# A change to a kernel

A Trainium2 kernel in raw Bass. Each change is traced through the code before it is run; then its result is given, and at the end why.

## The inputs

From the reference program:

~~~python
kernel_name = 'mk_pixart_seq_d4_seqx_r8_2be6e0'
~~~

The reference program's inputs, by name, type and shape:

~~~text
x: float32 [8, 56, 128]
ctx_1024: float32 [8, 1500, 128]
cond_1024: float32 [8, 128]
L0_xcond_Wq: float32 [128, 128]
L0_xcond_bq: float32 [128]
L0_xcond_Wkv: float32 [128, 256]
L0_xcond_bkv: float32 [256]
L0_xcond_Wp: float32 [128, 128]
L0_xcond_bp: float32 [128]
L0_xcond_Wss_q: float32 [128, 256]
L0_xcond_bss_q: float32 [256]
L0_xcond_Wss_kv: float32 [128, 256]
L0_xcond_bss_kv: float32 [256]
L1_xcond_ln_gamma: float32 [128]
L1_xcond_ln_beta: float32 [128]
L1_xcond_Wq: float32 [128, 128]
L1_xcond_Wk: float32 [128, 128]
L1_xcond_Wv: float32 [128, 128]
L1_xcond_router_W: float32 [384, 3]
L1_xcond_router_b: float32 [3]
L1_xcond_e_w1: float32 [3, 384, 256]
L1_xcond_e_b1: float32 [3, 256]
L1_xcond_e_w2: float32 [3, 256, 128]
L1_xcond_e_b2: float32 [3, 128]
L1_xcond_gate_w1: float32 [384, 128]
L1_xcond_gate_b1: float32 [128]
L1_xcond_gate_w2: float32 [128, 128]
L1_xcond_gate_b2: float32 [128]
L1_xcond_out_w: float32 [128, 128]
L1_xcond_out_b: float32 [128]
L2_xcond_W_mod: float32 [128, 768]
L2_xcond_b_mod: float32 [768]
L2_xcond_W_qkv: float32 [128, 384]
L2_xcond_b_qkv: float32 [384]
L2_xcond_W_proj: float32 [128, 128]
L2_xcond_b_proj: float32 [128]
L2_xcond_W_qc: float32 [128, 128]
L2_xcond_b_qc: float32 [128]
L2_xcond_W_kvc: float32 [128, 256]
L2_xcond_b_kvc: float32 [256]
L2_xcond_W_cproj: float32 [128, 128]
L2_xcond_b_cproj: float32 [128]
L2_xcond_W_mlp1: float32 [128, 512]
L2_xcond_b_mlp1: float32 [512]
L2_xcond_W_mlp2: float32 [512, 128]
L2_xcond_b_mlp2: float32 [128]
L3_xcond_adaln_w: float32 [128, 768]
L3_xcond_adaln_b: float32 [768]
L3_xcond_qkv_w: float32 [128, 384]
L3_xcond_qkv_b: float32 [384]
L3_xcond_sa_proj_w: float32 [128, 128]
L3_xcond_sa_proj_b: float32 [128]
L3_xcond_q_w: float32 [128, 128]
L3_xcond_q_b: float32 [128]
L3_xcond_kv_w: float32 [128, 256]
L3_xcond_kv_b: float32 [256]
L3_xcond_ca_proj_w: float32 [128, 128]
L3_xcond_ca_proj_b: float32 [128]
L3_xcond_fc1_w: float32 [128, 512]
L3_xcond_fc1_b: float32 [512]
L3_xcond_fc2_w: float32 [512, 128]
L3_xcond_fc2_b: float32 [128]
~~~

## The kernel

This version passes the check below. Parts that the changes do not touch are left out, as marked.

~~~python
from contextlib import ExitStack
import concourse.bass as bass
import numpy as np
from concourse import mybir
F32 = mybir.dt.float32
F32R = mybir.dt.float32r
BF16 = mybir.dt.bfloat16
ALU = mybir.AluOpType
ACT = mybir.ActivationFunctionType
AX = mybir.AxisListType
B, LQ, D = 8, 56, 128
S = 1500
NH, HD = 16, 8
NT = B * LQ
NC = 12
CK = S // NC
KB = 500
NJ = S // KB
CJ = KB // CK
HQ = NH * LQ
HALF = HQ // 2
NG = HQ // 128
GROUPS = [(3 * g, 3) for g in range(4)] + [(12, 2), (14, 2)]
PAIRS = NH // 2
SLOTS = [(0, 0), (0, 1), (0, 2), (1, 0), (1, 1), (2, 0)]
SHIFT_ROW = 16 * len(SLOTS)
OW = HD + 1
GW = 32
ONE = 24
MLP = 4 * D
E_N = 3
RING = 3
WEIGHTS = [
# ... lines 34 to 43 left out
for _name, _blocks, _cols in WEIGHTS:
    if _name == "L3_qkv_w":
        W_L3 = _w
        _w = 0
    W_AT[_name] = (_w + (W_AT["L1_Wq"][0] if _name.startswith("L3") and _name != "L3_adaln_w" else 0), _cols)
    _w += _blocks * _cols
L3_COLS = _w
MODS = [("L0.scale_q", "L0_Wss_q", "L0_bss_q", 0), ("L0.scale_kv", "L0_Wss_kv", "L0_bss_kv", 0),
# ... lines 52 to 58 left out
SCALES = 6
MOD = {m[0]: n for n, m in enumerate(MODS)}
VECTORS = [
# ... lines 62 to 71 left out
    V_AT[_name] = _v
    _v += _cols
V_AT["router_b"] = _v
V_COLS = _v + E_N
ANCHORED = [*[("L1_router_W", e, "router_b", e) for e in range(E_N)], ("L1_gate_w1", 0, "L1_gate_b1", 0),
            *[("L1_e_w1", (e, r), "L1_e_b1", 2 * e + r) for e in range(E_N) for r in range(2)]]
C_ID, C_HEAD = 0, 128
C_COLS = 128 + NH
HEAD_OF = [2 * (p % PAIRS) + p // 64 for p in range(D)]
FEATURE_AT = [HD * HEAD_OF[p] + (p // PAIRS) % HD for p in range(D)]
HEADED = {"L0_Wq": 1, "L0_bq": 1, "L0_Wkv": 1, "L0_bkv": 1, "L2_W_qkv": 2, "L2_b_qkv": 2, "L2_W_qc": 1, "L2_b_qc": 1,
          "L2_W_kvc": 1, "L2_b_kvc": 1, "L3_qkv_w": 2, "L3_qkv_b": 2, "L3_q_w": 1, "L3_q_b": 1, "L3_kv_w": 1,
          "L3_kv_b": 1}
GELU_IN = 0.7978845608028654
GELU_CUBE = 0.044715
REPLICA = 16 * len(SLOTS)
QB = 2 * LQ
TOK = NT // 4
KEPT = 5
CONSTS = 4
BUFFERS = 8
class Ticks:
    def __init__(self, sem, names):
        assert len(set(names)) == len(names), [n for n in names if names.count(n) > 1]
        self.sem, self.names, self.at = sem, names, 0
    def done(self, ins, name):
        assert self.names[self.at] == name, (self.names[self.at], name)
        self.at += 1
        return ins.then_inc(self.sem, 1)
    def after(self, name):
        return self.names.index(name) + 1
class Periods:
    def __init__(self, sem, steps):
        self.sem, self.names, self.leads = sem, [n for n, _ in steps], [d for _, d in steps]
        assert len(set(self.names)) == len(self.names)
        self.at = 0
    def start(self, eng, batches):
        self.has = {d: batches.get(d) is not None for d in (-1, 0, 1, 2)}
        self.at = 0
        if not any(self.has[d] for d in self.leads):
            self.at = len(self.names)
    def done(self, ins, name):
        i = self.names.index(name)
        assert i >= self.at, name
        step = i + 1 - self.at
        assert self.has[self.leads[i]] and not any(self.has[d] for d in self.leads[self.at:i]), name
        self.at = i + 1
        if not any(self.has[d] for d in self.leads[i + 1:]):
            step += len(self.names) - i - 1
            self.at = len(self.names)
        return ins.then_inc(self.sem, step)
    def end(self):
        assert self.at in (0, len(self.names)), (self.at, self.names)
    def place(self, name, d):
        i = self.names.index(name)
        return (d + max(self.leads) - self.leads[i]) * len(self.names) + i + 1
    def after(self, name, n):
        return n * len(self.names) + self.place(name, 0)
def wait_steps(eng, n, *steps):
    last = {}
    for plan, name, d in steps:
        last[plan] = max(last.get(plan, -9999), plan.place(name, d))
    for plan, at in last.items():
        eng.wait_ge(plan.sem, n * len(plan.names) + at)
def periods(eng, body):
    body(None, (0, 0, 0))
    with eng.Fori(0, (B - 2) // 2) as j:
        body((2 * j, 0, j), (2 * j + 1, 1, j))
        body((2 * j + 1, 1, j), (2 * j + 2, 0, j + 1))
    body((B - 2, 0, (B - 2) // 2), (B - 1, 1, (B - 2) // 2))
    body((B - 1, 1, (B - 2) // 2), None)
def later_periods(body, eng):
    body(None, None, (0, 0, 0), (1, 1, 0))
    body(None, (0, 0, 0), (1, 1, 0), (2, 0, 1))
    with eng.Fori(0, (B - 4) // 2) as j:
        body((2 * j, 0, j), (2 * j + 1, 1, j), (2 * j + 2, 0, j + 1), (2 * j + 3, 1, j + 1))
        body((2 * j + 1, 1, j), (2 * j + 2, 0, j + 1), (2 * j + 3, 1, j + 1), (2 * j + 4, 0, j + 2))
    h = B // 2
    body((B - 4, 0, h - 2), (B - 3, 1, h - 2), (B - 2, 0, h - 1), (B - 1, 1, h - 1))
    body((B - 3, 1, h - 2), (B - 2, 0, h - 1), (B - 1, 1, h - 1), None)
    body((B - 2, 0, h - 1), (B - 1, 1, h - 1), None, None)
    body((B - 1, 1, h - 1), None, None, None)
def pixart_program(nc, ctx_nat, ctx_T, x_T, cond_T, weights, vectors, consts, out):
    ctx = ExitStack()
    with ctx:
        def sb(name, shape, dt=F32):
            return ctx.enter_context(nc.sbuf_tensor(name, shape, dt))
        def pb(name, shape):
            return ctx.enter_context(nc.psum_tensor(name, shape, F32))
        def sem(name):
            return ctx.enter_context(nc.semaphore(name))
        w_sb = sb("w_sb", [D, W_L3])
        vec_sb = sb("vec_sb", [D, V_COLS])
        vec_half = sb("vec_half", [D, V_COLS])
        const_sb = sb("const_sb", [D, C_COLS])
        cond_sb = sb("cond_sb", [D, B])
        cond_t = sb("cond_t", [D, B])
        cond_silu = sb("cond_silu", [D, B])
        mod_sb = sb("mod_sb", [D, len(MODS), B])
        mean_mat = sb("mean_mat", [D, D])
        nat_sb = sb("nat_sb", [D, 2, NC, D])
        ctx_mv = sb("ctx_mv", [CK, B, NC, 2])
        mv_now = sb("mv_now", [CK, NC, 2])
        bn_tmp = sb("bn_tmp", [CK, NC, 6])
        norm_all = sb("norm_all", [CK, B, 3, NC])
        norm_now = sb("norm_now", [CK, 2, NC])
        hat_sb = sb("hat_sb", [CK, NC, D])
        ctxT_sb = sb("ctxT_sb", [D, S])
        key_sb = sb("key_sb", [D, S])
        part_sb = sb("part_sb", [D, 3, S], BF16)
        qpart_sb = sb("qpart_sb", [D, 3, B, 2, LQ], BF16)
        kstack = sb("kstack", [D, 2, PAIRS, S], BF16)
        qstack = sb("qstack", [D, PAIRS * B * QB + 16], BF16)
        own_val = sb("own_val", [LQ, B, NH, OW])
        own_max = sb("own_max", [D, PAIRS, B])
        own_maxb = sb("own_maxb", [D, PAIRS, B], BF16)
        own_maxparts = sb("own_maxparts", [D, 2, PAIRS, B])
        own_shift = sb("own_shift", [D, QB], BF16)
        own_rec = sb("own_rec", [LQ, 2, NH])
        own_out = sb("own_out", [LQ, 2, D])
        val_sb = sb("val_sb", [CK, 2, NC, len(GROUPS) * GW])
        prob_sb = sb("prob_sb", [D, 2, HQ])
        max_sb = sb("max_sb", [D, PAIRS, NJ])
        max1 = sb("max1", [D, PAIRS])
        maxb = sb("maxb", [D, PAIRS], BF16)
        maxparts = sb("maxparts", [D, PAIRS, 2])
        o_sb = sb("o_sb", [D, 5 * LQ])
        osum_r = sb("osum_r", [LQ, NH])
        on_sb = sb("on_sb", [LQ, D])
        xslice = sb("xslice", [D, 2, LQ])
        tok = sb("tok", [D, 11, NT])
        s_max = sb("s_max", [LQ, 2, 1])
        s_sum = sb("s_sum", [LQ, 2, 1])
        s_rec = sb("s_rec", [LQ, 1])
        sum_rep = sb("sum_rep", [D, LQ])
        anchors = sb("anchors", [D, len(ANCHORED), B])
        score_ps = pb("score_ps", [D, 2, 2, 512])
        oacc_ps = pb("oacc_ps", [D, 512])
        ring_ps = pb("ring_ps", [D, RING, 512])
        def w(name, block=0, lo=0, n=None):
            at, cols = W_AT[name]
            at += block * cols + lo
            return w_sb[:, at:at + (n or cols - lo)]
        def vec(name, j=0, half=False):
            at = V_AT[name] + j
            return (vec_half if half else vec_sb)[:, at:at + 1]
        part_flat = part_sb[:, :, :].rearrange("p a k -> p (a k)").bitcast(F32)
        def T(i):
            if i < 11:
                return tok[:, i, :]
            return part_flat[:, (i - 11) * NT:(i - 10) * NT]
        def scratch(i):
            return (key_sb[:, :] if i < 3 else prob_flat)[:, (i % 3) * NT:(i % 3 + 1) * NT]
        prob_flat = prob_sb[:, :, :].rearrange("p a k -> p (a k)")
        kpart_sb = prob_flat[:, 0:3 * NT // 2].bitcast(BF16).rearrange("p (a k) -> p a k", a=3)
        qsplit_sb = prob_flat[:, 3 * NT // 2:3 * NT].bitcast(BF16).rearrange("p (a k) -> p a k", a=3)
        def queries(p, n, cols=QB):
            return qstack[:, bass.ds((p * B + n) * QB, cols)]
        def by_batch(ap):
            return ap.rearrange("p (b q) -> p b q", q=LQ)
        def mod(name):
            return mod_sb[:, MOD[name], :].unsqueeze(2).broadcast_to([D, B, LQ])
        ident = const_sb[:, C_ID:C_ID + 128]
        x_t, xc_t, xh_t, q_t, k_t, o_t = (T(i) for i in range(6))
        eps_sb = sb("eps_sb", [D, 2])
        tok_var = sb("tok_var", [TOK, 4])
        tok_rstd = sb("tok_rstd", [TOK, 4])
        minus_half = sb("minus_half", [TOK, 4])
        consts_ready = sem("constants_ready")
        settled = sem("settled")
        ev_t = T(6)
        logit = (q_t, k_t, o_t)
        hidden = [T(9), T(10), T(11), T(13), scratch(0), scratch(1)]
        curve = [T(8), T(14), scratch(2), scratch(3), scratch(4), scratch(5)]
        def settle(eng):
            eng.sem_inc(settled, 1)
        def stack_queries(sp, ready, stacked):
            for part in range(3):
                ready(sp, part)
                for slot, (_, qpart) in enumerate(SLOTS):
                    if qpart == part:
                        sp.dma_start(qstack[16 * slot:16 * slot + 16, 0:PAIRS * B * QB]
                                     .rearrange("r (p k) -> r p k", p=PAIRS),
                                     qpart_sb[:, part, :, :, :].rearrange("r b e q -> r (b e q)"))\
                            .then_inc(stacked, 16)
        def stack_keys(sp, src, part, u, cols, stacked):
            for slot, (kpart, _) in enumerate(SLOTS):
                if kpart == part:
                    sp.dma_start(kstack[16 * slot:16 * slot + 16, u, :, cols], src[:, part, cols])\
                        .then_inc(stacked, 16)
        class Heads:
            def __init__(self, tag, wkey, wval, bkey, bval, hat, modulated=False):
                self.tag, self.wkey, self.wval, self.bkey, self.bval = tag, wkey, wval, bkey, bval
                self.hat, self.modulated = hat, modulated
                J = range(NJ)
                mm = [f"M{j}.{p}" for p in range(PAIRS) for j in J]
                self.mm = mm
                T3 = [f"T{j}" for j in J] if hat else []
                if hat:
                    beside = {1: ["OT"], 2: ["OTT"], 3: [*T3, *mm[0:2]], 4: ["K0", *mm[2:5]], 5: mm[5:8],
                              6: ["K1", *mm[8:10]], 7: mm[10:13], 8: ["K2", *mm[13:15]], 9: mm[15:18], 10: mm[18:21],
                              11: mm[21:24]}
                else:
                    beside = {1: ["K0", "OT"], 2: ["OTT"], 3: ["K1", *mm[0:2]], 4: mm[2:5], 5: ["K2", *mm[5:8]],
                              6: mm[8:11], 7: mm[11:14], 8: mm[14:16], 9: mm[16:19], 10: mm[19:21], 11: mm[21:24]}
                pe = []
                for c in range(NC):
                    more = beside.get(c, [])
                    pe += [f"S{c}", *more[:-1]] + ([f"PV{c - 1}"] if c else []) + more[-1:]
                pe += [f"PV{NC - 1}", "V0", "V1", "MTa", "MTb", "V2"]
                act = []
                for c in range(NC):
                    act += [f"E{c}", *(T3 if c == 3 else [])]
                    for j in J:
                        if f"K{j}" in beside.get(c, []):
                            act += [f"k0.{j}", f"K{j}"]
                act += ["V0", "V1", "shift1", "V2"]
                dve = ["O", *(["norm", "hat0"] if hat else []), "sum0", "sum1", "norm0", "norm1",
                       *(["hat1"] if hat else []), "OTT", *(["hat2"] if hat else []), *mm, "maxall", "maxb", "part0", "part1", "shift0"]
                pool = [f"{s}{j}" for j in J for s in ("rest", "k1.", "k2.")]
                LEAD = {"S": 0, "P": 0, "E": 0, "O": -1, "s": -1, "n": -1, "T": 2, "K": 2, "V": 2, "k": 2, "h": 2, "r": 2}
                def lead(n):
                    return 2 if n == "norm" else 1 if n in ("shift0", "shift1") else LEAD.get(n[0], 1)
                self.lead = lead
                self.orders = {"pe": pe, "act": act, "dve": dve, "pool": pool}
                of_context = {"pe": "TKV", "act": "TkKV", "dve": ("norm", "hat0", "hat1", "hat2"), "pool": "rk"}
                def context(eng, n):
                    mine = of_context[eng]
                    return n in mine if isinstance(mine, tuple) else n[0] in mine
                self.context = context
                self.plans = {}
                for eng, order in self.orders.items():
                    for which in (False, True):
                        steps = [(n, lead(n)) for n in order if context(eng, n) == which]
                        kind = "context" if which else "attention"
                        self.plans[eng, which] = Periods(sem(f"{tag}_{eng}_{kind}_done"), steps) if steps else None
                self.loaded = [sem(f"{tag}_contextT_loaded{u}") for u in range(2)] if not hat else None
                self.nat_loaded = [sem(f"{tag}_context_loaded{u}") for u in range(2)] if hat else None
                self.stacked = [sem(f"{tag}_keys_stacked{u}") for u in range(2)]
                self.qstacked = sem(f"{tag}_queries_stacked")
                self.rows_clear = sem(f"{tag}_rows_clear")
                self.reader = {}
                for j in J:
                    self.reader |= {f"T{j}": ("act", f"T{j}"), f"K{j}": ("act", f"K{j}"), f"V{j}": ("act", f"V{j}")}
                for m in mm:
                    self.reader[m] = ("dve", m)
                self.reader |= {"MTa": ("dve", "shift0"), "MTb": ("act", "shift1"), "OT": ("dve", "norm1"),
                                "OTT": ("dve", "OTT")}
                self.bank, at, kept = {}, 0, []
                for n in [n for n in pe if n in self.reader]:
                    while at % RING in kept[:1]:
                        at += 1
                    self.bank[n] = at % RING
                    kept = [self.bank[n]] * KEPT if n[0] == "K" and n != "K0" else kept[1:]
                    at += 1
                self.users = {}
            def context_T(self, u):
                return ctxT_sb[:, :] if self.hat else nat_sb[:, u, :, :].rearrange("p c k -> p (c k)")[:, 0:S]
            def at(self, eng, name, d=0):
                return self.plans[eng, self.context(eng, name)], name, d
            def after(self, eng, name, n):
                plan = self.at(eng, name)[0]
                return plan.sem, plan.after(name, n)
            def done(self, eng, ins, name):
                self.at(eng, name)[0].done(ins, name)
            def ring_read(self, name):
                bank, lead = self.bank[name], self.lead(name)
                last = self.users.get(bank)
                self.users[bank] = (name, lead)
                if last is None:
                    return []
                return [self.at(*self.reader[last[0]], last[1] - lead)]
            def run(self, eng, engine, emit, prev, cur, nxt, far, third=None):
                batches = {-1: prev, 0: cur, 1: nxt, 2: far}
                first = not nxt and far
                plans = [self.plans[eng, c] for c in ((True,) if first else (False, True))]
                plans = [p for p in plans if p]
                if not third:
                    for plan in plans:
                        plan.start(engine, batches)
                if eng == "pe":
                    if first and not third:
                        self.users = {}
                    elif not first:
                        self.users = {b: (n, d - 1) for b, (n, d) in self.users.items()}
                for name in self.orders[eng]:
                    if self.at(eng, name)[0] in plans and batches[self.lead(name)] and \
                            (third is None or name[0] in ("T", "kK", "V")[third]):
                        emit(name, batches[self.lead(name)], prev, cur, nxt)
                if third in (None, 2):
                    for plan in plans:
                        plan.end()
            def pe_step(self, pe):
                def emit(name, batch, prev, cur, nxt):
                    n, u, half = batch
                    free = self.ring_read(name) if name in self.bank else []
                    ps = ring_ps[:, self.bank[name], :] if name in self.bank else None
                    if name[0] == "T":
                        wait_steps(pe, n, self.at("dve", f"hat{name[1:]}"), *free)
                        j = int(name[1:])
                        for c in range(CJ):
                            last = pe.transpose(ps[:, c * CK:(c + 1) * CK], hat_sb[:, j * CJ + c, :],
                                                ident[0:CK, 0:CK])
                    elif name[0] == "K":
                        j = int(name[1:])
                        if self.loaded and j == 0:
                            pe.wait_ge(self.loaded[u], 16 * (half + 1))
                        wait_steps(pe, n, *([self.at("act", f"T{j}")] if self.hat else []), *free)
                        last = pe.matmul(ps[:, 0:KB], self.wkey, self.context_T(u)[:, j * KB:(j + 1) * KB],
                                         start=True, stop=True)
                    elif name[0] == "V":
                        j = int(name[1:])
                        wait_steps(pe, n, *free)
                        for c in range(CJ):
                            k0 = (j * CJ + c) * CK
                            last = pe.matmul(ps[0:CK, c * D:(c + 1) * D], self.context_T(u)[:, k0:k0 + CK], self.wval,
                                             start=True, stop=True)
                    elif name[0:2] == "MT":
                        wait_steps(pe, n, self.at("dve", "part1"), *free)
                        for i in range(4):
                            last = pe.transpose(ps[0:2, i * D:(i + 1) * D],
                                                maxparts[:, i + (4 if name == "MTb" else 0), :], ident)
                    elif name[0] == "M":
                        j, p = (int(t) for t in name[1:].split("."))
                        if name == self.mm[0]:
                            pe.wait_ge(self.stacked[u], REPLICA * (half + 1))
                            pe.wait_ge(self.qstacked, REPLICA)
                            pe.wait_ge(self.rows_clear, 1)
                        wait_steps(pe, n, *free)
                        last = pe.matmul(ps[:, 0:KB], queries(p, n, D), kstack[:, u, p, j * KB:(j + 1) * KB],
                                         start=True, stop=True)
                    elif name[0] == "S":
                        c = int(name[1:])
                        need = [self.at("dve", "shift0"), self.at("act", "shift1")] if c == 0 else []
                        if c >= 2:
                            need.append(self.at("act", f"E{c - 2}"))
                        elif prev:
                            need.append(self.at("act", f"E{NC - 2 + c}", -1))
                        wait_steps(pe, n, *need)
                        for p in range(PAIRS):
                            at = (p % 4) * 2 * LQ
                            last = pe.matmul(score_ps[0:CK, c % 2, p // 4, at:at + 2 * LQ],
                                             kstack[:, u, p, c * CK:(c + 1) * CK],
                                             queries(p, n), start=True, stop=True)
                    elif name[0] == "P":
                        c = int(name[2:])
                        wait_steps(pe, n, self.at("act", f"E{c}"), *([self.at("act", "V2")] if c == 0 else []),
                                   *([self.at("dve", "O", -1)] if c == 0 and prev else []))
                        for g, (h0, nh) in enumerate(GROUPS):
                            q = g % 4
                            at = 0 if g < 4 else 3 * LQ
                            last = pe.matmul(oacc_ps[q * GW:(q + 1) * GW, at:at + nh * LQ],
                                             val_sb[0:CK, u, c, g * GW:(g + 1) * GW],
                                             prob_sb[0:CK, c % 2, h0 * LQ:(h0 + nh) * LQ],
                                             start=(c == 0 and g < 4), stop=(c == NC - 1), skip_group_check=True)
                    elif name == "OT":
                        wait_steps(pe, n, self.at("dve", "O"), *free)
                        settle(pe)
                        for i in range(5):
                            rows = D if i < 3 else 64
                            at = 128 * i if i < 3 else 384 + 64 * (i - 3)
                            last = pe.transpose(ps[0:LQ, at:at + rows], o_sb[0:rows, i * LQ:(i + 1) * LQ],
                                                ident[0:rows, 0:rows])
                    elif name == "OTT":
                        wait_steps(pe, n, self.at("dve", "norm1"), *free)
                        settle(pe)
                        last = pe.transpose(ps[:, 0:LQ], on_sb[:, :], ident[0:LQ, 0:LQ])
                    self.done("pe", last, name)
                return emit
            def act_step(self, act):
                def emit(name, batch, prev, cur, nxt):
                    n, u, half = batch
                    ps = ring_ps[:, self.bank[name], :] if name in self.bank else None
                    if name[0] == "T":
                        j = int(name[1:])
                        act.wait_ge(*self.after("pe", name, n))
                        settle(act)
                        src, dst = ps[:, 0:KB], ctxT_sb[:, j * KB:(j + 1) * KB]
                        if self.modulated:
                            ins = act.activation(dst, src, ACT.Identity,
                                                 bias=mod_sb[:, MOD["L0.shift_kv"], bass.ds(n, 1)],
                                                 scale=mod_sb[:, MOD["L0.scale_kv"], bass.ds(n, 1)])
                        else:
                            ins = act.copy(dst, src)
                    elif name[0] in "kK":
                        j = int(name[-1])
                        cols, src = slice(j * KB, (j + 1) * KB), ring_ps[:, self.bank[f"K{j}"], 0:KB]
                        if name[0] == "k":
                            act.wait_ge(*self.after("pe", f"K{j}", n))
                            if j == 0 and nxt:
                                act.wait_ge(self.stacked[1 - u], REPLICA * (half + 1 if u else half))
                                wait_steps(act, n, self.at("pool", f"k2.{NJ - 1}", -1))
                            dst = part_sb[:, 0, cols]
                        else:
                            dst = key_sb[:, cols]
                        ins = act.activation(dst, src, ACT.Identity, bias=self.bkey)
                    elif name[0] == "V":
                        j = int(name[1:])
                        act.wait_ge(*self.after("pe", name, n))
                        src = ps[0:CK, :].rearrange("p (c k) -> p c k", c=CJ)
                        dst = val_sb[0:CK, u, j * CJ:(j + 1) * CJ, :].rearrange("p c (g k) -> p c g k", k=GW)
                        act.copy(dst[:, :, 0:4, 0:24], src[:, :, 0:96].rearrange("p c (g k) -> p c g k", k=24))
                        ins = act.copy(dst[:, :, 4:6, 0:16], src[:, :, 96:128].rearrange("p c (g k) -> p c g k", k=16))
                    elif name[0] == "E":
                        c = int(name[1:])
                        need = [self.at("pe", f"S{c}")]
                        if c < 2 and prev:
                            need.append(self.at("pe", f"PV{NC - 2 + c}", -1))
                        elif c >= 2:
                            need.append(self.at("pe", f"PV{c - 2}"))
                        wait_steps(act, n, *need)
                        dst = prob_sb[0:CK, c % 2, :].rearrange("p (h q) -> p h q", h=2)
                        ins = act.activation(dst, score_ps[0:CK, c % 2, :, 0:HALF], ACT.Exp)
                    else:
                        act.wait_ge(*self.after("pe", "MTb", n))
                        settle(act)
# ... lines 488 to 490 left out
            def shift(self, half, n):
                rows = ring_ps[0:2, self.bank[("MTa", "MTb")[half]], :].rearrange("r (p k) -> r p k", p=4)[:, :, 0:QB]
                dst = qstack[SHIFT_ROW:SHIFT_ROW + 2, 0:PAIRS * B * QB].rearrange("r (p k) -> r p k", p=PAIRS)
                return dst[:, 4 * half:4 * half + 4, bass.ds(n * QB, QB)], rows
            def dve_step(self, dve):
                def view(base, off, dims):
                    return bass.AP(tensor=base.tensor, offset=base.offset + off, ap=[list(base.ap[0])] + dims)
                def emit(name, batch, prev, cur, nxt):
# ... lines 499 to 520 left out
                    elif name == "maxall":
                        dve.wait_ge(*self.after("dve", self.mm[-1], n))
                        ins = dve.tensor_reduce(max1[:, :], max_sb[:, :, :], AX.X, ALU.max)
                    elif name == "maxb":
# ... lines 525 to 580 left out
            def emitter(self, eng):
                return {"pe": self.pe_step, "act": self.act_step, "dve": self.dve_step, "pool": self.pool_step}[eng]
            def first_context(self, eng, engine, third=None):
                self.run(eng, engine, self.emitter(eng)(engine), None, None, None, (0, 0, 0), third)
            def clear_rows(self, pool, own_scores):
                pool.wait_ge(own_scores, B)
                pool.wait_ge(*self.after("pool", f"k2.{NJ - 1}", 0))
                pool.memset(qstack[SHIFT_ROW:SHIFT_ROW + 2, :].bitcast(F32), 0.0).then_inc(self.rows_clear, 1)
                pool.wait_ge(self.rows_clear, 1)
            def later(self, eng, engine):
                emit = self.emitter(eng)(engine)
                later_periods(lambda *batches: self.run(eng, engine, emit, *batches), engine)
            def load_nat(self, sp, n, u):
                sp.dma_start(nat_sb[0:CK, u, :, :], ctx_nat[n]).then_inc(self.nat_loaded[u], 16)
            def load_T(self, sp, n, u):
                sp.dma_start(self.context_T(u), ctx_T[n]).then_inc(self.loaded[u], 16)
            def sync_batch(self, sp, before, this):
                n, u, half = this
                last = isinstance(n, int) and n == B - 1
                if before and not last:
                    if self.hat:
                        sp.wait_ge(*self.after("dve", f"hat{NJ - 1}", before[0]))
# ... lines 603 to 606 left out
                if not isinstance(n, int) or n >= 2:
                    sp.wait_ge(*self.after("pe", f"S{NC - 1}", n - 2))
                for part, (eng, name) in enumerate((("act", "k0"), ("pool", "k1"), ("pool", "k2"))):
                    sp.wait_ge(*self.after(eng, f"{name}.{NJ - 1}", n))
                    stack_keys(sp, part_sb, part, u, slice(0, S), self.stacked[u])
            def sync_load(self, sp):
                if self.hat:
                    self.load_nat(sp, 0, 0)
                    self.load_nat(sp, 1, 1)
                else:
                    self.load_T(sp, 0, 0)
                    self.load_T(sp, 1, 1)
            def sync_later(self, sp):
                self.sync_batch(sp, (0, 0, 0), (1, 1, 0))
                with sp.Fori(0, (B - 4) // 2) as j:
                    self.sync_batch(sp, (2 * j + 1, 1, j), (2 * j + 2, 0, j + 1))
                    self.sync_batch(sp, (2 * j + 2, 0, j + 1), (2 * j + 3, 1, j + 1))
                self.sync_batch(sp, (B - 3, 1, B // 2 - 2), (B - 2, 0, B // 2 - 1))
                self.sync_batch(sp, (B - 2, 0, B // 2 - 1), (B - 1, 1, B // 2 - 1))
        class Own:
            def __init__(self, tag, wval, bval):
                self.wval, self.bval = wval, bval
                names = ("values_made", "values_in", "max_scores", "maxima", "max_parts", "shifts_turned", "shifts_in",
                         "scores", "probs", "attended", "sums", "normed", "turned", "finished", "rows_clear",
                         "shifts_placed", "queries_stacked", "keys_stacked")
                self.s = {n: sem(f"{tag}_{n}") for n in names}
# ... lines 633 to 657 left out
                def scores(n, r):
                    for p in range(PAIRS):
                        at = (p % 4) * 2 * LQ
                        last = pe.matmul(score_ps[:, r, p // 4, at:at + 2 * LQ], kstack[:, 1, p, n * LQ:n * LQ + D],
                                         queries(p, n), start=True, stop=True)
                    last.then_inc(s["scores"], 1)
# ... lines 664 to 730 left out
            def gpsimd(self, pool, rows_free, earlier):
                s = self.s
                for name, n in (("maxima", 2), ("attended", 2), ("normed", 1), ("finished", 1)):
                    pool.sem_inc(s[name], n)
                rows_free(pool)
                earlier(pool)
                pool.memset(qstack[SHIFT_ROW:SHIFT_ROW + 2, :].bitcast(F32), 0.0).then_inc(s["rows_clear"], 1)
                pool.wait_ge(s["rows_clear"], 1)
            def sync(self, sp, queries_ready, keys_ready, buffers_free):
                s = self.s
                buffers_free(sp)
                stack_queries(sp, queries_ready, s["queries_stacked"])
                for part in range(3):
                    keys_ready(sp, part)
                    stack_keys(sp, kpart_sb, part, 1, slice(0, NT), s["keys_stacked"])
            def sync_shifts(self, sp):
                s = self.s
                sp.wait_ge(s["shifts_in"], 1)
                sp.dma_start(qstack[SHIFT_ROW:SHIFT_ROW + 2, 0:PAIRS * B * QB].rearrange("r (k q) -> r k q", q=QB),
                             own_shift[:, :]).then_inc(s["shifts_placed"], 16)
        class Evidence:
            def __init__(self):
                self.pe = Periods(sem("ev_pe_done"), [("PT0", 0), ("PT1", 0), ("S", 1), ("U", 0)])
                self.act = Periods(sem("ev_act_done"), [("PT0", 0), ("PT1", 0), ("E", 1)])
                self.dve = Periods(sem("ev_dve_done"), [("rec", 0), ("max", 1), ("rep", 0), ("U", 0)])
                self.pool = Periods(sem("ev_pool_done"), [("q", 1)])
                self.loaded = [sem(f"ev_contextT_loaded{u}") for u in range(2)]
                self.nat_loaded = [sem(f"ev_context_loaded{u}") for u in range(2)]
                self.bank = {"PT0": 0, "PT1": 1, "U": 2}
            def context_T(self, u):
                return (part_flat if u else ctxT_sb[:, :])[:, 0:S]
            def probs(self, u):
                return (prob_flat if u else key_sb[:, :])[0:LQ, 0:S]
            def scores(self):
                return score_ps[0:LQ, :, :, :].rearrange("p a b c -> p (a b) c")[:, 0:NJ, 0:KB]
            def tensor(self, pe, before):
                P, A, V, G = self.pe, self.act, self.dve, self.pool
                before(pe)
                def body(cur, nxt):
                    P.start(pe, {0: cur, 1: nxt})
                    if cur:
# ... lines 772 to 774 left out
                        for i in range(2):
                            for c in range(6):
                                k0 = (6 * i + c) * CK
                                last = pe.transpose(ring_ps[0:CK, self.bank[f"PT{i}"], c * LQ:(c + 1) * LQ],
                                                    self.probs(u)[:, k0:k0 + CK], ident[0:LQ, 0:LQ])
                            P.done(last, f"PT{i}")
                    if nxt:
# ... lines 782 to 799 left out
            def scalar(self, act):
                P, A, V = self.pe, self.act, self.dve
# ... lines 802 to 816 left out
            def vector(self, dve):
                P, A, V = self.pe, self.act, self.dve
# ... lines 819 to 837 left out
            def gpsimd(self, pool, before):
                P, G = self.pe, self.pool
                before(pool)
                def body(cur, nxt):
                    G.start(pool, {0: cur, 1: nxt})
                    if nxt:
                        n, u, half = nxt
                        if cur:
                            pool.wait_ge(P.sem, P.after("S", cur[0]))
                            settle(pool)
                        G.done(pool.tensor_copy(xslice[:, u, :], by_batch(q_t)[:, n, :]), "q")
                    G.end()
                periods(pool, body)
            def sync(self, sp):
                P = self.pe
# ... lines 853 to 855 left out
                def body(cur, nxt):
                    if not cur or isinstance(cur[0], int) and cur[0] >= B - 2:
                        return
                    n, u, half = cur
                    sp.wait_ge(P.sem, P.after("S", n))
                    sp.dma_start(self.context_T(u), ctx_T[n + 2]).then_inc(self.loaded[u], 16)
                    sp.wait_ge(P.sem, P.after("U", n))
                    sp.dma_start(nat_sb[0:CK, u, :, :], ctx_nat[n + 2]).then_inc(self.nat_loaded[u], 16)
                periods(sp, body)
        class Dense:
            def __init__(self, tag, products, curves, values):
                self.pe = Ticks(sem(f"{tag}_pe_done"), [p[0] for p in products])
                self.act = Ticks(sem(f"{tag}_act_done"), curves)
                self.dve = Ticks(sem(f"{tag}_dve_done"), values)
                self.pool = Ticks(sem(f"{tag}_pool_done"), [v.replace(".vs", ".rs") for v in values if v.endswith(".vs")])
                self.products = products
            def ps(self, name):
                return ring_ps[:, self.pe.names.index(name) % RING, 0:NT]
            def product(self, pe, name, pairs, out=None):
                i = self.pe.names.index(name)
                if i >= RING:
                    _, reader, step = self.products[i - RING]
                    plan = self.act if reader == "act" else self.dve
                    pe.wait_ge(plan.sem, plan.after(step))
                for k, (lhsT, rhs) in enumerate(pairs):
                    last = pe.matmul(self.ps(name) if out is None else out, lhsT, rhs, start=(k == 0),
                                     stop=(k == len(pairs) - 1))
                self.pe.done(last, name)
            @staticmethod
            def ln_products(t):
                return [(f"{t}.mean", "dve", f"{t}.xc"), (f"{t}.var", "dve", f"{t}.vs"), (f"{t}.rep", "dve", f"{t}.xh")]
            @staticmethod
            def ln_values(t):
                return [f"{t}.xc", f"{t}.sq", f"{t}.vs", f"{t}.xh"]
# ... lines 890 to 912 left out
            def ln_pool(self, pool, t):
                pool.wait_ge(self.dve.sem, self.dve.after(f"{t}.vs"))
                self.pool.done(pool.tensor_tensor(tok_rstd[:, :], tok_var[:, :], minus_half[:, :], ALU.pow), f"{t}.rs")
            def step(self, dve, ins, name):
                self.dve.done(ins, name)
                dve.wait_ge(self.dve.sem, self.dve.after(name))
            def ln_dve(self, dve, t, eps, meanwhile=None):
                dve.wait_ge(self.pe.sem, self.pe.after(f"{t}.mean"))
                self.step(dve, dve.tensor_tensor(xc_t, x_t, self.ps(f"{t}.mean"), ALU.subtract), f"{t}.xc")
                self.step(dve, dve.tensor_tensor(T(6), xc_t, xc_t, ALU.mult), f"{t}.sq")
                if meanwhile:
                    meanwhile()
                dve.wait_ge(self.pe.sem, self.pe.after(f"{t}.var"))
                self.step(dve, dve.tensor_scalar(tok_var[:, :], self.ps(f"{t}.var")[0:TOK, 0:4], eps, None, ALU.add),
                          f"{t}.vs")
                dve.wait_ge(self.pe.sem, self.pe.after(f"{t}.rep"))
                self.step(dve, dve.tensor_tensor(xh_t, xc_t, self.ps(f"{t}.rep"), ALU.mult), f"{t}.xh")
            def split(self, dve, x, parts, t):
                self.step(dve, dve.tensor_copy(parts[0], x), f"{t}.0")
                self.step(dve, dve.tensor_tensor(T(6), x, parts[0], ALU.subtract), f"{t}.r")
                self.step(dve, dve.tensor_copy(parts[1], T(6)), f"{t}.1")
                self.step(dve, dve.tensor_tensor(parts[2], T(6), parts[1], ALU.subtract), f"{t}.2")
            def to_blocks(self, act):
                for part in range(3):
                    act.wait_ge(self.dve.sem, self.dve.after(f"q.{'012'[part]}"))
                    for e in range(2):
                        half = slice(64 * e, 64 * e + 64)
                        self.act.done(act.copy(qpart_sb[half, part, :, e, :], by_batch(qsplit_sb[half, part, :])),
                                      f"b{part}{e}")
            def modulate(self, dve, scale, shift, t):
                self.step(dve, dve.tensor_tensor(by_batch(xh_t), by_batch(xh_t), mod(scale), ALU.mult), f"{t}.scaled")
                self.step(dve, dve.tensor_tensor(by_batch(xh_t), by_batch(xh_t), mod(shift), ALU.add), f"{t}.shifted")
            def gated(self, dve, y, gate, t):
                self.step(dve, dve.tensor_tensor(by_batch(y), by_batch(y), mod(gate), ALU.mult), f"{t}.gated")
                self.step(dve, dve.tensor_tensor(x_t, x_t, y, ALU.add), f"{t}.x")
        L = Dense
        BLOCKS = [f"b{part}{e}" for part in range(3) for e in range(2)]
# ... lines 950 to 959 left out
        H = [(e, r) for e in range(E_N) for r in range(2)]
        def own_products(t):
            return [*L.ln_products(t), (f"{t}.q", "dve", f"{t}.q"), (f"{t}.k", "dve", f"{t}.k")]
        def own_values(t):
            return [*L.ln_values(t), f"{t}.scaled", f"{t}.shifted", f"{t}.q", *[f"q.{s}" for s in "0r12"], f"{t}.k", *[f"k.{s}" for s in "0r12"]]
# ... lines 965 to 980 left out
        NAMES = {"L2": dict(qkv="L2_W_qkv", qkv_b="L2_b_qkv", proj="L2_W_proj", proj_b="L2_b_proj", q="L2_W_qc",
# ... lines 982 to 989 left out
        def end_part(l, follow):
            return Dense(f"de{l}", [("proj", "dve", "x"), *L.ln_products("ln"), *[(f"u{j}", "dve", f"u{j}") for j in J4],
                                    ("y", "dve", "y"), *(own_products("own") if follow else [])],
                         [*[f"sq{j}" for j in J4], *[f"t{j}" for j in J4], *(BLOCKS if follow else [])],
                         ["x", *L.ln_values("ln"), "m.scaled", "m.shifted",
                          *[f"{s}{j}" for s in ("u", "in", "h") for j in J4],
                          "y", "y.gated", "y.x", *(own_values("own") if follow else [])])
        d_end = {"L2": end_part("L2", True), "L3": end_part("L3", False)}
        def own_pe(d, pe, l, x_ready):
            d.ln_pe(pe, "own", x_ready)
            pe.wait_ge(d.dve.sem, d.dve.after("own.shifted"))
            d.product(pe, "own.q", [(w(NAMES[l]["qkv"], 0, 0, 128), xh_t)])
            d.product(pe, "own.k", [(w(NAMES[l]["qkv"], 0, 128, 128), xh_t)])
        def own_dve(d, dve, l):
            d.ln_dve(dve, "own", 1e-6)
            d.modulate(dve, f"{l}.scale_a", f"{l}.shift_a", "own")
            dve.wait_ge(d.pe.sem, d.pe.after("own.q"))
            d.step(dve, dve.tensor_scalar(q_t, d.ps("own.q"), vec(NAMES[l]["qkv_b"], 0), HD ** -0.5, ALU.add, ALU.mult),
                   "own.q")
            d.split(dve, q_t, [qsplit_sb[:, i, :] for i in range(3)], "q")
            dve.wait_ge(d.pe.sem, d.pe.after("own.k"))
            d.step(dve, dve.tensor_scalar(k_t, d.ps("own.k"), vec(NAMES[l]["qkv_b"], 1), None, ALU.add), "own.k")
            d.split(dve, k_t, [kpart_sb[:, i, :] for i in range(3)], "k")
        def anchored(k, c):
            name, block, _, _ = ANCHORED[k]
            if name == "L1_router_W":
                return w(name, c, block, 1).broadcast_to([D, D])
            if name == "L1_gate_w1":
                return w(name, c)
            return w(name, 3 * block[0] + c, block[1] * D, D)
        def anchor(k):
            return anchors[:, k, :].unsqueeze(2).broadcast_to([D, B, LQ])
        def last_output(att):
            if isinstance(att, Own):
                return att.s["finished"], B // 2 + 1
            if isinstance(att, Heads):
                return att.after("dve", "OTT", B - 1)
            return att.dve.sem, att.dve.after("U", B - 1)
        def ready(d, name):
            return lambda eng, part="": eng.wait_ge(d.dve.sem, d.dve.after(f"{name}{part}"))
        def queries_ready(d):
            return lambda eng, part: eng.wait_ge(d.act.sem, d.act.after(f"b{part}1"))
# ... lines 1032 to 1139 left out
        def _(pe):
# ... lines 1141 to 1190 left out
            own2.tensor(pe, ready(d2, "own.k"), lambda i: a2.first_context("pe", pe, i),
                        lambda i: pe.wait_ge(*a2.after("act", ("T2", "K2", "V2")[i], 0)))
            for l in ("L2", "L3"):
                d, nm = d_mid[l], NAMES[l]
# ... lines 1195 to 1210 left out
                if l == "L2":
# ... lines 1212 to 1214 left out
                    own3.tensor(pe, ready(d, "own.k"), lambda i: a3.first_context("pe", pe, i),
                                lambda i: i and pe.wait_ge(*a3.after("act", ("", "K2", "V2")[i], 0)))
        @block.scalar
        def _(act):
# ... lines 1219 to 1271 left out
            def statistics(u, n, k):
                dve.wait_ge(stats_kept, k + 1)
                for c in range(NC):
                    last = dve.bn_stats(bn_tmp[:, c, :], nat_sb[0:CK, u, c, :])
                last.then_inc(stats_done, 1)
                dve.wait_ge(stats_done, k + 3)
                settle(dve)
                for c in range(NC):
                    last = dve.bn_aggr(mv_now[:, c, :], bn_tmp[:, c, :])
                last.then_inc(stats_joined, 1)
                dve.wait_ge(stats_joined, k + 1)
                dve.tensor_copy(ctx_mv[:, n, :, :], mv_now[:, :, :]).then_inc(stats_kept, 1)
# ... lines 1284 to 1290 left out
            def last_statistics(u):
                dve.wait_ge(a0.nat_loaded[u], 16)
                statistics(u, u, B - 2 + u)
# ... lines 1294 to 1399 left out
def kernel(**inputs):
# ... lines 1401 to 1429 left out
    args = [nc.dram_tensor(name, value.shape, F32, kind="ExternalInput").ap() for name, value in arrays.items()]
    out = nc.dram_tensor("out_T", (D, NT), F32, kind="ExternalOutput").ap()
# ... lines 1432 to 1435 left out
~~~

## The check

Each version is built for the chip and then run in the instruction-level simulator with its race detector on. The run must end, and the outputs must be finite and agree with the reference within bounds. A version can fail by a data race, a semaphore race, a deadlock, NaN or inf, wrong values, a read of memory that it has not written, or a refusal by the build. The simulator fills memory that was never written with NaN and refuses most reads of bytes that still belong to an earlier tile.

## Change 1, to the kernel above

~~~diff
--- before.py
+++ after.py
@@ -282,9 +282,8 @@
                 act = []
                 for c in range(NC):
                     act += [f"E{c}", *(T3 if c == 3 else [])]
-                    for j in J:
-                        if f"K{j}" in beside.get(c, []):
-                            act += [f"k0.{j}", f"K{j}"]
+                    act += [f"K{j}" for j in J if c and f"K{j}" in beside.get(c - 1, [])]
+                    act += [f"k0.{j}" for j in J if f"K{j}" in beside.get(c, [])]
                 act += ["V0", "V1", "shift1", "V2"]
                 dve = ["O", *(["norm", "hat0"] if hat else []), "sum0", "sum1", "norm0", "norm1",
                        *(["hat1"] if hat else []), "OTT", *(["hat2"] if hat else []), *mm, "maxall", "maxb", "part0", "part1", "shift0"]
~~~

### Trace

1. The diff has one hunk, in `Heads.__init__`, altering the list `act`. Before, the entry for chunk c was `E{c}`, the T steps at c == 3, then `k0.j`, `K{j}` for the j in `beside[c]`. After, `K{j}` from `beside[c - 1]` comes first, then `k0.j` from `beside[c]`. So each `K{j}` moves one chunk later, behind `E{c+1}`. Touched: the two reads of the ring bank of K{j}, the writes of `part_sb[:, 0, cols]` and `key_sb[:, cols]`, and the act attention and context semaphores. No shape, bank or buffer changes.

2. Are all names still present once? With `hat` true, K0, K1, K2 stand in `beside` 4, 6, 8, so k0.0, k0.1, k0.2 fall at c = 4, 6, 8 and K0, K1, K2 at c = 5, 7, 9. Without `hat` the chunks are 1, 3, 5, and K falls at 2, 4, 6. All lie below NC = 12, so nothing is lost, and `K0` never needs c = 0.

3. Do the semaphore counts move? Act's context steps are "TkKV". Filtered, the hat order is T0 T1 T2 k0.0 K0 k0.1 K1 k0.2 K2 V0 V1 V2, as before. The attention steps E and shift1 also keep their relative order. `Periods.place` gives the same numbers, and `done` is called in `self.orders` order, so no build assertion trips. What moves is the interleaving of the two plans on one ScalarE queue, which the Trainium skill describes as strict FIFO.

4. Does the later K read hold up a ring bank without `hat`? PE's ring order is K0, OT, OTT, K1, mm0, ..., with banks 0, 1, 2, 0. K1 needs K0 read. K0 follows E2, and S2 and PV0 are issued before K1, so it closes. K1 keeps bank 0 for KEPT = 5: mm0 to mm4 take 1, 2, 1, 2, 1. K2 then takes 2 and mm5 takes 0. mm5 waits for act K1, behind E4; S4 and PV2 precede mm5. K2's bank 2 comes back at mm11, in chunk 7 after S7; act K2 sits behind E6, which needs S6 and PV4. This ordering closes.

5. The same for `hat` true. The `pe` list for chunks 3 to 5 is S3, T0, T1, T2, mm0, PV2, mm1; S4, K0, mm2, mm3, PV3, mm4; S5, mm5, mm6, PV4, mm7. Ring entries and banks from `at % RING`: OT 0, OTT 1, T0 2, T1 0, T2 1, mm0 2, mm1 0, K0 1, mm2 2, mm3 0, mm4 1. K0 is exempt from KEPT by `n != "K0"`, so no bank is skipped. mm4 therefore reuses K0's bank 1.

6. What does mm4 wait for? `ring_read` finds the last user `("K0", 2)`, and mm4 has lead 1, so it returns `self.at("act", "K0", 1)`. For mm4 of batch n + 1 this means K0 of batch n + 2, in the same period. `wait_steps(pe, n, *free)` puts this on the PE queue before mm4's matmul. In the second call of `later_periods`, `body(None, (0, 0, 0), (1, 1, 0), (2, 0, 1))`, all of cur, nxt and far exist, so the S, M and K steps are all emitted.

7. Can act reach K0 then? Its queue now reads E4, k0.0, E5, K0. E5 waits for `self.at("pe", "S5")` and PV3. S5 is behind mm4 in PE's program, and mm4's wait is unsatisfied. The cycle is mm4 → act K0 → E5 → S5 → mm4. Could k0.0 meet the wait? Its context place is one lower than K0's, and `done` adds 1 for it, so the count stays one short. In the old order K0 preceded E5 and needed only S4, so the cycle was absent.

8. Is a hat instance run? `a2.after("act", ("T2", "K2", "V2")[i], 0)` names a T step, which only hat plans hold, and `a0.nat_loaded[u]` is indexed, which exists only with `hat`. The first period has cur None, so E and S are absent and it passes; the second has them.

9. Does the move open a race first? Pool's printed names follow K, but pool_step is left out; the K read itself remains guarded by the bank's reader wait. The blocked cycle depends on program order alone, so no schedule avoids it. The forecast is that PE and ScalarE stop at the first full hat period, with mm4 waiting on K0 and E5 on S5.

Verdict before the run: it deadlocks (chance of passing: 3 in 100).

### Result

The version deadlocked.

~~~text
DeadlockException: Deadlock detected!
simulate(): machine quiescent with 67 timeline(s) still parked — deadlock:
  core 0 I-11081: parked on SemWait { wait: SyncWait { sync_type: semaphore, id: 106, ant_name: Some("att0_pe_attention_done"), wait_mode: sem_ge_imm, wait_value: Some(68), wait_reg: None }, receive_overhead_ns: 7 }
  core 0 I-13636: parked on SemWait { wait: SyncWait { sync_type: semaphore, id: 106, ant_name: Some("att0_pe_attention_done"), wait_mode: sem_ge_reg, wait_value: None, wait_reg: Some("SP_tmp_144") }, receive_overhead_ns: 0 }
[cut]
~~~

## Trying a fix

Step 7 found this cycle. `att0_pe_attention_done` holds 52 steps per period; 68 is 52 + 16, mm4 of batch 1. The wait on SP's register is printed without its value, and the list is cut. Moving mm4 behind S5 frees E5 and keeps every ring bank.

~~~diff
--- before.py
+++ after.py
@@ -269,5 +269,5 @@
                 T3 = [f"T{j}" for j in J] if hat else []
                 if hat:
-                    beside = {1: ["OT"], 2: ["OTT"], 3: [*T3, *mm[0:2]], 4: ["K0", *mm[2:5]], 5: mm[5:8],
+                    beside = {1: ["OT"], 2: ["OTT"], 3: [*T3, *mm[0:2]], 4: ["K0", *mm[2:4]], 5: mm[4:8],
                               6: ["K1", *mm[8:10]], 7: mm[10:13], 8: ["K2", *mm[13:15]], 9: mm[15:18], 10: mm[18:21],
                               11: mm[21:24]}
~~~

PE now issues S4, K0, mm2, PV3, mm3, S5, mm4. E5 needs S5 and PV3, both ahead of mm4, so K0 is read. K1 behind E7 is first needed by mm13 after S8, and K2 behind E9 by mm19 after S10. Ring order and banks stay, and counts follow the list. Without `hat`, mm5 and mm11 also close. The remaining risk lies in left-out steps that rely on the old interleaving. Chance of passing: 90 in 100.

The patched version passed the check.

The pass confirms that the cycle through mm4 is gone and that no further fault stops this check; the patched version was not run on a chip. It cures the fault and keeps all of the change. It gives up issuing mm4 ahead of S5 and mm3 ahead of PV3: chunk 4 keeps two `mm` products and chunk 5 takes four. Another place to mend is the exemption `n != "K0"`, though lifting it for `hat` would shift later banks, also in `first_context`; this was not run.

## Why change 1 failed

The rule is that nothing ahead of a bank's evacuation on its own queue may need a step queued behind the bank's next writer. It follows from `ring_read`, which puts the reader's wait in front of that writer. Here the exemption `n != "K0"` lets mm4 take bank 1 so soon. Before the change K0 followed E4, which needs only S4 and PV2, both ahead of mm4.

The Trainium skill calls ScalarE's queue strict FIFO and has TensorE's matmuls start and complete in program order, so a chip would hang as well (not run).

The trace in hindsight. The forecast was right, and by the real cause. Step 7 decided it, on step 5's bank count and step 6's `self.at("act", "K0", 1)`. Recounted, step 5's banks, step 4's banks and the chunk numbers of step 2 hold. Step 7's "needed only S4" is false: it leaves out PV2, which E4 also waits for, and PE's own K0 product, which k0.0 waits for. Both also precede mm4.

The name `att0` agrees with step 8, which inferred a `hat` instance from `a0.nat_loaded[u]`. Step 9 left the Pool side open because `pool_step` is left out, and step 4 argued that the order without `hat` closes. The deadlock settled neither, as the run stopped earlier. The patched version keeps the later K reads and passed, so neither brought a fault that this check finds.

To carry over. When an evacuation of a shared PSUM bank is moved later on its engine's queue, find the next writer of that bank and check that nothing now ahead of the evacuation needs a step queued behind that writer.
